# Local attention with channel gating, then a modulated deformable 3x3 convolution

A Trainium2 kernel in raw Bass, and a series of changes to it. Each change is traced through the code, then its result is given.

The kernel gives each engine its own program inside one `nc.Block()`, and only semaphores order them. Normalised images are pooled, projected to queries, keys and values in PSUM, and combined over nine taps with a max-subtracted softmax and a tanh gate; a convolution then yields offsets and masks. Bilinear sampling runs in `sampling`, 72 steps of selection matmuls, hat functions on the scalar and GPSIMD engines, and products on the vector engine. One pass always runs, and further passes run in a register loop when the largest offset exceeds `REACH`. `reach` waits for a plain count in the first pass and for `it * PER[signal] + n` in the later ones.

## The inputs

The reference program's inputs, by name, type and shape:

~~~text
x: float32 [8, 64, 16, 16]
L0_conv_W_qkv: float32 [256, 64]
L0_conv_b_qkv: float32 [256]
L0_conv_W1: float32 [32, 64]
L0_conv_b1: float32 [32]
L0_conv_W2: float32 [64, 32]
L0_conv_b2: float32 [64]
L0_conv_Wp: float32 [64, 64]
L0_conv_bp: float32 [64]
L1_conv_w_om: float32 [108, 64, 3, 3]
L1_conv_b_om: float32 [108]
L1_conv_w_dcn: float32 [64, 64, 3, 3]
~~~

## The kernel

This version passes the check below. Parts that the changes do not touch are left out, as marked.

~~~python
import concourse.bass as bass
from concourse import mybir
from contextlib import ExitStack
B, C, H, W = 8, 64, 16, 16
HW = H * W
HALVES = 2
J = B // HALVES
P = HALVES * C
N = J * HW
ALL = B * HW
TAPS = 9
PH, PW = H + 2, W + 2
HEADS, HD = 8, 8
SCALE = float(HD) ** -0.5
EPS = 1e-5
GC = 2
DG = 4
CG = C // DG
PAIRS = (TAPS + 1) // 2
OM = 3 * DG * TAPS
ND = DG * TAPS
STACK = 3 * ND
STRIP = 4
STRIPS = H // STRIP
WROWS = P // W
REACH = 2
SHIFTS = 5
FIRST_ROW = -(1 + REACH) - WROWS * (SHIFTS // 2)
SROWS = (STRIPS - 1) * STRIP + 2 + WROWS
TROWS = WROWS * (SHIFTS - 1) + SROWS
BANK = 512
OUTS = ALL // BANK
HF = HW // 2
CHUNKS = 3
TC = TAPS // CHUNKS
CONV = [0, 1, 2, 3]
TAPSTEPS = 6
CENTER = SHIFTS // 2
POOL_TAPS = 3
STEPS = 9
T = B * STEPS
RING = 12
HX = 6
LEAD = 4
BLOCKS = 5 * 3
WGROUPS = J * BLOCKS // 4
BY_POOL = (1, 3, 5, 7)
YW = [2 * HW, 2 * HW, HW]
MSLOT = 3 * BANK + 3 * HW
MASKS = {0: {4: 0, 8: 1}, 1: {0: 2, 2: 3, 4: 4, 8: 5}}
CHUNK, VALS = 6, 3
SEL_Y = {1: 0, 3: 1, 7: 2}
FINAL = 5
def bank_of(b):
    blk, kj = divmod(b, 3)
    ki, dp = divmod(blk, 2)
    return ki, dp, kj, 3 * ki + kj
def relu_count(t, pool):
    return sum((k % STEPS in BY_POOL) == pool for k in range(t + 1))
# ... lines 60 to 71 left out
def bass_local_attention_then_deformable_conv(nc, x, cf, wom, sel16, rows16, out):
    fp32, bf16, fp16 = mybir.dt.float32, mybir.dt.bfloat16, mybir.dt.float16
    i32, u16 = mybir.dt.int32, mybir.dt.uint16
    ALU = mybir.AluOpType
    ACT = mybir.ActivationFunctionType
    AX = mybir.AxisListType
    KEPT = [("gnp", P), ("gnd", P), ("ident", P), ("wfin", PAIRS * C), ("fold", C), ("bias", 8), ("table", SHIFTS)]
    ATTENTION = [("wqkv", 4 * P), ("w1", P), ("w2", P), ("wp", P), ("headsum", 2 * 32)]
    with ExitStack() as ctx:
        def sb(name, shape, dt=fp32):
            return ctx.enter_context(nc.sbuf_tensor(name, shape, dt))
        def sem(name):
            return ctx.enter_context(nc.semaphore(name))
        def views(words, *names):
            out_, at = {}, 0
            for key, n in names:
                out_[key] = words[:, at:at + n]
                at += n
            assert at <= words.shape[1], (at, words.shape)
            return out_
# ... lines 92 to 110 left out
        PAD = J * PH * PW
# ... lines 112 to 126 left out
        ATT = [("pooled", N), ("q", N), ("chans", N), ("hidden", N), ("img", PAD), ("kpad", PAD), ("hsum", J * PH * W),
# ... lines 128 to 146 left out
        ps = ctx.enter_context(nc.psum_tensor("ps", [P, 8 * BANK], fp32))
        def bank(i, n=1):
            return ps[:, i * BANK:(i + n) * BANK]
        def images(t, w=HW):
            return t[:, :].rearrange("p (j n) -> p j n", j=J)
        def padded(t):
            return t[:, :].rearrange("p (j r c) -> p j r c", j=J, r=PH)
        def shifted(t, tap):
            return padded(t)[:, :, tap // 3:tap // 3 + H, tap % 3:tap % 3 + W]
        def halfimages(ap, c):
            return grid(ap)[:, 2 * c:2 * c + 2]
        def grid(ap):
            return ap.rearrange("p (j r c) -> p j r c", j=J, r=H)
        def block_diagonal(n):
            return xs[:, n * P:(n + 1) * P]
        def transposed(g, d):
            return bank(g % 4)[0:C].rearrange("p (g d c) -> p g d c", d=2, c=CG)[:, :, d]
        def window_groups(g, d):
            rows = xs[d * C:(d + 1) * C, g * BANK:(g + 1) * BANK]
            return rows.rearrange("p (g d c) -> p g d c", d=2, c=CG)[:, :, d]
        def by_matrix(t, a, dp):
            return t[:, (2 * a + dp) * 2 * P:(2 * a + dp + 1) * 2 * P]
        def mask_columns(t, tap):
            return t[:, tap // 2 * P:(tap // 2 + 1) * P].rearrange("p (d e c) -> p e d c", d=DG, e=2)[:, tap % 2]
        def mask_slice(c, k):
            at = c % 2 * MSLOT
            if k < 3:
                return masks[:, at + k * BANK:at + (k + 1) * BANK]
            return masks[:, at + 3 * BANK + (k - 3) * HW:at + 3 * BANK + (k - 2) * HW]
        def mask_of(i, part):
            c, side_ = divmod(i, 2)
            at = c % 2 * MSLOT
            if part < 2:
                m = masks[:, at:at + 3 * BANK].rearrange("p (k i n) -> p k i n", k=3, i=2)[:, :, side_, part * HF:(part + 1) * HF]
            else:
                m = masks[:, at + 3 * BANK:at + MSLOT].rearrange("p (k i n) -> p k i n", k=3, i=2)[:, :, side_]
            return m.rearrange("p k (s n) -> p s k n", s=2)
        s_x = [sem("s_x0"), sem("s_x1")]
        s_cst, s_wom, s_sel, s_rows = sem("s_cst"), sem("s_wom"), sem("s_sel"), sem("s_rows")
        s_zero = sem("s_zero")
        s_bn = sem("s_bn")
        s_kept, s_bcast, s_byd, s_selxd = sem("s_kept"), sem("s_bcast"), sem("s_byd"), sem("s_selxd")
        s_perm, s_wtap, s_wzero, s_wfin = sem("s_perm"), sem("s_wtap"), sem("s_wzero"), sem("s_wfin")
        s_stats, s_pair, s_eps, s_rstd = sem("s_stats"), sem("s_pair"), sem("s_eps"), sem("s_rstd")
        s_pool, s_qkv, s_ev, s_chans = sem("s_pool"), sem("s_qkv"), sem("s_ev"), sem("s_chans")
        s_up, s_hid, s_down, s_gate = sem("s_up"), sem("s_hid"), sem("s_down"), sem("s_gate")
        s_prod, s_prodpool, s_log, s_dlog, s_exp, s_prob, s_hi, s_lo = (sem(n) for n in (
            "s_prod", "s_prodpool", "s_log", "s_dlog", "s_exp", "s_prob", "s_hi", "s_lo"))
        s_pb, s_pv, s_pbcopy, s_pvpool, s_pvsum, s_att, s_attn, s_proj = (sem(n) for n in (
            "s_pb", "s_pv", "s_pbcopy", "s_pvpool", "s_pvsum", "s_att", "s_attn", "s_proj"))
        s_dve = sem("s_dve")
        s_x2, s_x2seq = sem("s_x2"), sem("s_x2seq")
        s_tall, s_dup0, s_dup1 = sem("s_tall"), sem("s_dup0"), sem("s_dup1")
        s_conv, s_omraw, s_om, s_parts = (sem(n) for n in ("s_conv", "s_omraw", "s_om", "s_parts"))
        s_stack = {k: [sem(f"s_{k}stack{n}") for n in range(len(CONV))] for k in "xym"}
        s_amaxed = sem("s_amaxed")
        s_amax, s_amaxT, s_choice = sem("s_amax"), sem("s_amaxT"), sem("s_choice")
        s_spread, s_minus, s_xszero = sem("s_spread"), sem("s_minus"), sem("s_xszero")
        s_staged, s_ybias = sem("s_staged"), sem("s_ybias")
        s_tr, s_xsa, s_xsd = sem("s_tr"), sem("s_xsa"), sem("s_xsd")
        s_mb, s_mask = sem("s_mb"), sem("s_mask")
        s_sely, s_absy, s_hiy, s_uy, s_loy = (sem(n) for n in ("s_sely", "s_absy", "s_hiy", "s_uy", "s_loy"))
        s_selx, s_absx, s_hxa, s_hxp = (sem(n) for n in ("s_selx", "s_absx", "s_hxa", "s_hxp"))
        s_by, s_mult, s_chunk, s_vals, s_fin, s_acc = (sem(n) for n in (
            "s_by", "s_mult", "s_chunk", "s_vals", "s_fin", "s_acc"))
        s_settled = sem("s_settled")
        s_fold, s_y, s_out = sem("s_fold"), sem("s_y"), sem("s_out")
        PER = {s_selx: T, s_absx: T, s_hxa: relu_count(T - 1, False), s_hxp: relu_count(T - 1, True), s_by: T, s_mult: T,
               s_chunk: CHUNK * B, s_vals: VALS * B, s_fin: B, s_acc: B, s_sely: 3 * B, s_absy: 3 * B, s_hiy: 3 * B,
               s_uy: 3 * B, s_loy: 3 * B, s_mb: CHUNK * len(CONV), s_mask: CHUNK * len(CONV), s_tr: WGROUPS,
               s_xsa: (WGROUPS + 1) // 2, s_xsd: WGROUPS // 2}
        def reach(eng, signal, n, it):
            if not isinstance(it, int):
                eng.wait_ge(signal, it * PER[signal] + n)
            elif n > 0:
                eng.wait_ge(signal, n)
        def settled(eng, it):
            if not isinstance(it, int):
                eng.sem_inc(s_settled, 1)
        QKV = [(0, 0), (1, 0), (0, 1), (1, 1), (3, 0), (3, 1), (2, 0), (2, 1)]
        QK = 4
        BORDER = [2, 0, 3, 1] + list(range(4, TAPS))
        PB = [4, 6, 0]
        block = ctx.enter_context(nc.Block())
        @block.sync
        def _(sp):
            for c in range(2):
                sp.dma_start(xin[:, c * BANK:(c + 1) * BANK], x[:, c * BANK:(c + 1) * BANK]).then_inc(s_x[c], 16)
            sp.dma_start(bcast[:, 2 * DG * P:], sel16["bcast"][:, 3 * DG * P:]).then_inc(s_bcast, 16)
            sp.dma_start(womt[:, :], wom).then_inc(s_wom, 16)
            sp.dma_start(selx.bitcast(u16), sel16["selx"]).then_inc(s_selxd, 16)
            by = sel16["bcast"][:, DG * P:3 * DG * P].rearrange("p (g d a q x) -> p g a q d x", g=2, d=2, a=2, q=2)
            for a in range(2):
                for dp in range(2):
                    for half in range(2):
                        dst = by_matrix(bcast, a, dp)[:, half * P:(half + 1) * P].rearrange("p (d x) -> p d x", d=2)
                        sp.dma_start(dst, by[:, dp, a, half]).then_inc(s_byd, 16)
            sp.dma_start(sely[:, :].bitcast(u16), sel16["sely"]).then_inc(s_sel, 16)
            for k in range(3):
# ... lines 246 to 268 left out
        def _(pool):
            nc.gpsimd.memset(img[:, :], 0.0).then_inc(s_zero, 1)
            nc.gpsimd.memset(hsum[:, :], 0.0).then_inc(s_zero, 1)
            nc.gpsimd.memset(minushalf[:, :], -0.5).then_inc(s_zero, 1)
            nc.gpsimd.memset(kpad[:, :], 0.0).then_inc(s_zero, 1)
            nc.gpsimd.memset(vpad[:, :], 0.0).then_inc(s_zero, 1)
            nc.gpsimd.memset(wb[:, :], 0.0).then_inc(s_wzero, 1)
            nc.gpsimd.memset(dup[0], 0.0).then_inc(s_zero, 1)
            nc.gpsimd.memset(dup[1], 0.0).then_inc(s_zero, 1)
            pool.wait_ge(s_zero, 7)
            pool.wait_ge(s_eps, 1)
            nc.gpsimd.tensor_tensor(rstd[:, :], vareps[:, :], minushalf[:, :], ALU.pow).then_inc(s_rstd, 1)
            pool.wait_ge(s_pool, 2)
            nc.gpsimd.memset(tall[:, :], 0.0).then_inc(s_zero, 1)
            for c in range(2):
                pool.wait_ge(s_ev, 2 + 2 * c)
                for t in range(TAPS - POOL_TAPS, TAPS):
                    nc.gpsimd.tensor_tensor(halfimages(prod[:, t * N:(t + 1) * N], c), halfimages(q[:, :], c),
                                            shifted(kpad, t)[:, 2 * c:2 * c + 2], ALU.mult).then_inc(s_prodpool, 1)
            pool.wait_ge(s_byd, 16 * 8)
            nc.gpsimd.tensor_scalar(minus_by[:, :], bcast[:, 0:2 * DG * P], -1.0, None, ALU.mult).then_inc(s_minus, 1)
            pool.wait_ge(s_log, 2 * TAPS)
            pool.wait_ge(s_down, 2)
            nc.gpsimd.memset(xs[:, :], 0.0).then_inc(s_xszero, 1)
            pool.wait_ge(s_ev, 8)
            for t in range(2):
                pool.wait_ge(s_pbcopy, t + 1)
                nc.gpsimd.tensor_tensor(grid(prod[:, t * N:(t + 1) * N]), grid(prod[:, t * N:(t + 1) * N]),
                                        shifted(vpad, t), ALU.mult).then_inc(s_pvpool, 1)
            pool.wait_ge(s_pvpool, 2)
            nc.gpsimd.tensor_tensor(prod[:, 0:N], prod[:, 0:N], prod[:, N:2 * N], ALU.add).then_inc(s_pvpool, 1)
            pool.wait_ge(s_pv, 6)
            nc.gpsimd.tensor_tensor(prod[:, 6 * N:7 * N], prod[:, 6 * N:7 * N], prod[:, 7 * N:8 * N],
                                    ALU.add).then_inc(s_pvpool, 1)
            pool.wait_ge(s_selxd, 16)
            for dp in range(2):
                for d2 in range(2):
                    at = (2 * dp + d2) * W
                    src = selx.rearrange("p (t c) -> p t c", t=TAPS)[:, :, at:at + W]
                    dst = selx2[:, dp * TAPS * P:(dp + 1) * TAPS * P].rearrange(
                        "p (t d r x) -> p t d r x", t=TAPS, d=2, r=4)[:, :, d2]
                    nc.gpsimd.tensor_copy(dst, src.unsqueeze(2).to_broadcast([STACK + 2, TAPS, 4, W])).then_inc(s_spread, 1)
            pool.wait_ge(s_eps, 2)
            nc.gpsimd.tensor_tensor(rstd[:, :], vareps[:, :], minushalf[:, :], ALU.pow).then_inc(s_rstd, 1)
            def low_y(i, e, hats, it):
                k, w = 3 * i + e, YW[e]
                reach(pool, s_hxp, hats, it)
                d = disty[C:P, k % 2 * BANK:k % 2 * BANK + w]
                hi = haty[i % 2][C:P, e * BANK:e * BANK + w]
                reach(pool, s_hiy, k + 1, it)
                settled(pool, it)
                nc.gpsimd.tensor_scalar(d, d, 1.0, 1.0, ALU.min, ALU.subtract).then_inc(s_uy, 1)
                reach(pool, s_uy, k + 1, it)
                nc.gpsimd.tensor_tensor(hi, d, hi, ALU.add).then_inc(s_loy, 1)
            def minus_hat_x(t, lows, it):
                reach(pool, s_loy, lows, it)
                h = hx[:, t % HX * BANK:(t % HX + 1) * BANK]
                reach(pool, s_absx, t + 1, it)
                settled(pool, it)
                nc.gpsimd.tensor_scalar(h, h, 1.0, 1.0, ALU.min, ALU.subtract).then_inc(s_hxp, 1)
            def sampling(it):
                for e in range(3):
                    low_y(0, e, 0, it)
                for t in range(LEAD):
                    if t in BY_POOL:
                        minus_hat_x(t, 3, it)
                lows = 3
                for t in range(T):
                    i, m = divmod(t, STEPS)
                    if t + LEAD < T and (t + LEAD) % STEPS in BY_POOL:
                        minus_hat_x(t + LEAD, lows, it)
                    if m in SEL_Y and i + 1 < B:
                        low_y(i + 1, SEL_Y[m], relu_count(min(t + LEAD, T - 1), True), it)
                        lows += 1
            sampling(0)
            pool.wait_ge(s_choice, 1)
            passes = pool.value_load(choice[0:1, 0:1], min_val=1, max_val=SHIFTS)
            with pool.If(passes > 1):
                with pool.Fori(1, passes) as it:
                    pool.wait_ge(s_acc, it * B)
                    shift = nc.s_assert_within((it - 1) + it // (CENTER + 1), 0, SHIFTS - 1)
                    nc.gpsimd.tensor_copy(images(staged), images(tall)[:, :, bass.ds(shift * (WROWS * W), SROWS * W)]
                                          ).then_inc(s_staged, 1)
                    sampling(it)
        @block.scalar
        def _(act):
            act.dma_start(kept[:, :], cf[:, 0:kept.shape[1]]).then_inc(s_kept, 16)
            act.dma_start(attw, cf[:, kept.shape[1]:]).then_inc(s_cst, 16)
            act.wait_ge(s_kept, 16)
            act.wait_ge(s_zero, 5)
            nc.scalar.copy(by_tap[:, :].rearrange("p (a d c) -> p a d c", a=2, d=DG),
                           ident.rearrange("p (d a c) -> p a d c", a=2, d=DG)).then_inc(s_perm, 1)
            act.wait_ge(s_wtap, 1)
            act.wait_ge(s_wzero, 1)
            lower, upper = slice(0, C), slice(C, P)
            straight = bank(5)[:, 0:PAIRS * C].rearrange("p (k o) -> p k o", o=C)
            swapped = bank(6)[:, 0:PAIRS * C].rearrange("p (k o) -> p k o", o=C)
            wa3 = wa[:, :].rearrange("p (k o) -> p k o", o=C)
            wb3 = wb[:, :].rearrange("p (k h o) -> p k h o", k=3, h=2)
            nc.scalar.copy(wa3[lower, 0:3:2], straight[lower, 0:2]).then_inc(s_wfin, 1)
            nc.scalar.copy(wa3[lower, 1], swapped[lower, 0]).then_inc(s_wfin, 1)
            nc.scalar.copy(wa3[upper, 0:3:2], straight[upper, 1:3]).then_inc(s_wfin, 1)
            nc.scalar.copy(wa3[upper, 1], swapped[upper, 2]).then_inc(s_wfin, 1)
            nc.scalar.copy(wb3[lower, 0:3:2, 0], straight[lower, 3:5]).then_inc(s_wfin, 1)
            nc.scalar.copy(wb3[lower, 1, 0], swapped[lower, 3]).then_inc(s_wfin, 1)
            nc.scalar.copy(wb3[upper, 0:3:2, 1], swapped[upper, 3:5]).then_inc(s_wfin, 1)
            nc.scalar.copy(wb3[upper, 1, 1], straight[upper, 3]).then_inc(s_wfin, 1)
            def out_of_qkv(n):
                t, c = QKV[n]
                dst = {0: halfimages(q[:, :], c), 1: shifted(kpad, 4)[:, 2 * c:2 * c + 2],
                       2: shifted(vpad, 4)[:, 2 * c:2 * c + 2], 3: halfimages(chans[:, :], c)}[t]
                act.wait_ge(s_qkv, n + 1)
                nc.scalar.activation(dst, bank(2 * t + c).rearrange("p (j r c) -> p j r c", j=2, r=H), ACT.Identity,
                                     bias=bias[:, t:t + 1], scale=1.0 / TAPS).then_inc(s_ev, 1)
            for n in range(QK + 2):
                out_of_qkv(n)
            for k in range(CHUNKS):
                act.wait_ge(s_dlog, k + 1)
                e = dlog[:, k * TC * HF:(k + 1) * TC * HF]
                nc.scalar.activation(e, e, ACT.Exp, scale=SCALE).then_inc(s_exp, 1)
            for n in range(QK + 2, len(QKV)):
                out_of_qkv(n)
            for c in range(2):
                act.wait_ge(s_up, c + 1)
                nc.scalar.activation(hidden[:, c * BANK:(c + 1) * BANK], bank(6 + c), ACT.Relu,
                                     bias=bias[:, 4:5]).then_inc(s_hid, 1)
            act.wait_ge(s_chans, 1)
            for c in range(2):
                act.wait_ge(s_down, c + 1)
                nc.scalar.activation(gate[:, c * BANK:(c + 1) * BANK], bank(6 + c), ACT.Tanh, bias=b2half[:, :],
                                     scale=0.5).then_inc(s_gate, 1)
            for k in range(CHUNKS):
                act.wait_ge(s_prob, k + 1)
                cols = slice(k * TC * HF, (k + 1) * TC * HF)
                nc.scalar.copy(phi[:, cols], dlog[:, cols]).then_inc(s_hi, 1)
            for n in range(2):
                pos = BORDER.index(n)
                act.wait_ge(s_pb, pos + 1)
                nc.scalar.copy(prod[:, n * N:(n + 1) * N], bank(PB[pos % 3], 2)).then_inc(s_pbcopy, 1)
            act.wait_ge(s_tall, J)
            act.wait_ge(s_zero, 7)
            source = images(tall)[C:P, :, -FIRST_ROW * W:(-FIRST_ROW + H) * W].rearrange("p j (r c) -> p j r c", r=H)
            nc.scalar.copy(shifted(dup[1], 4)[0:C], source).then_inc(s_dup1, 1)
            nc.scalar.copy(shifted(dup[1], 3)[C:P], source).then_inc(s_dup1, 1)
            def offsets(n):
                act.wait_ge(s_conv, n + 1)
                if n >= 2:
                    act.wait_ge(s_amaxed, n - 1)
                o = om[:, n % 2 * BANK:(n % 2 + 1) * BANK]
                nc.scalar.activation(o, bank(4 + n % 2 * 2)[0:OM], ACT.Identity, bias=bias[0:OM, 7:8]).then_inc(s_omraw, 1)
                act.wait_ge(s_omraw, n + 1)
                nc.scalar.activation(o[0:ND], o[0:ND], ACT.Tanh, scale=0.5).then_inc(s_om, 1)
            def window_out(g, it):
                reach(act, s_tr, g + 1, it)
                for d in range(2):
                    ins = nc.scalar.copy(window_groups(g, d), transposed(g, d))
                ins.then_inc(s_xsa, 1)
            def mask_out(c, k, src, it):
                reach(act, s_mb, CHUNK * c + k + 1, it)
                if c >= 2:
                    reach(act, s_vals, VALS * 2 * (c - 1), it)
                nc.scalar.copy(mask_slice(c, k), src[:, 0:BANK if k < 3 else HW]).then_inc(s_mask, 1)
            def distance_y(i, e, it):
                k, w = 3 * i + e, YW[e]
                reach(act, s_sely, k + 1, it)
                reach(act, s_loy, k - 1, it)
                d = disty[:, k % 2 * BANK:k % 2 * BANK + w]
                nc.scalar.activation(d, bank(7)[:, 0:w], ACT.Abs, bias=ybias[:, :]).then_inc(s_absy, 1)
                reach(act, s_absy, k + 1, it)
                reach(act, s_by, STEPS * (i - 1), it)
                nc.scalar.activation(haty[i % 2][:, e * BANK:e * BANK + w], d, ACT.Relu, bias=1.0,
                                     scale=-1.0).then_inc(s_hiy, 1)
            def distance_x(t, it):
                h = hx[:, t % HX * BANK:(t % HX + 1) * BANK]
                reach(act, s_selx, t + 1, it)
                reach(act, s_mult, t - HX + 1, it)
                nc.scalar.activation(h, bank(5), ACT.Abs).then_inc(s_absx, 1)
                if t % STEPS not in BY_POOL:
                    reach(act, s_absx, t + 1, it)
                    nc.scalar.activation(h, h, ACT.Relu, bias=1.0, scale=-1.0).then_inc(s_hxa, 1)
            def sampling(it):
                for t in range(T):
                    i, m = divmod(t, STEPS)
                    if t + LEAD < T:
                        distance_x(t + LEAD, it)
                    if m in SEL_Y and i + 1 < B:
                        distance_y(i + 1, SEL_Y[m], it)
                    if m in MASKS[i % 2] and i // 2 + 1 < len(CONV):
                        mask_out(i // 2 + 1, MASKS[i % 2][m], bank(7), it)
# ... lines 458 to 494 left out
        def _(dve):
            chain = [0]
            def link(ins):
                chain[0] += 1
                ins.then_inc(s_dve, 1)
                dve.wait_ge(s_dve, chain[0])
            def norm_stats(src, j):
                for i in (j, j + 1):
                    nc.vector.bn_stats(halfstat[:, 6 * i:6 * i + 6], src[:, i * HW:(i + 1) * HW]).then_inc(s_bn, 1)
                n = bn[0] = bn[0] + 2
                dve.wait_ge(s_bn, n)
                for i in (j, j + 1):
                    nc.vector.bn_aggr(meanvar[:, 2 * i:2 * i + 2], halfstat[:, 6 * i:6 * i + 6]).then_inc(s_stats, 1)
            def norm(src, n):
                dve.wait_ge(s_pair, n)
                link(nc.vector.tensor_copy(pair[:, :], bank(7)[:, 0:4 * J]))
                gap = pair[:, 2 * J:4 * J].rearrange("p (j s) -> p j s", s=2)[:, :, 0]
                var = pair[:, 0:2 * J].rearrange("p (j s) -> p j s", s=2)[:, :, 1]
                link(nc.vector.tensor_tensor(gap2[:, :], gap, gap, ALU.mult))
                nc.vector.scalar_tensor_tensor(vareps[:, :], gap2[:, :], EPS, var, ALU.add, ALU.add).then_inc(s_eps, 1)
                dve.wait_ge(s_rstd, n)
            def normalise(dst, src, j, rows=slice(0, P)):
                return nc.vector.tensor_scalar(dst, grid(src[:, :])[rows, j], pair[rows, 2 * j:2 * j + 1],
                                               rstd[rows, j:j + 1], ALU.subtract, ALU.mult)
# ... lines 519 to 527 left out
            for c in range(2):
                im = padded(img)[:, 2 * c:2 * c + 2]
                hs = hsum[:, :].rearrange("p (j r c) -> p j r c", j=J, r=PH)[:, 2 * c:2 * c + 2]
                mid = hs[:, :, 1:H + 1, :]
                po = halfimages(pooled[:, :], c)
                link(nc.vector.tensor_tensor(mid, im[:, :, 1:H + 1, 0:W], im[:, :, 1:H + 1, 1:W + 1], ALU.add))
                link(nc.vector.tensor_tensor(mid, mid, im[:, :, 1:H + 1, 2:W + 2], ALU.add))
                link(nc.vector.tensor_tensor(po, hs[:, :, 0:H, :], hs[:, :, 1:H + 1, :], ALU.add))
                nc.vector.tensor_tensor(po, po, hs[:, :, 2:H + 2, :], ALU.add).then_inc(s_pool, 1)
            dve.wait_ge(s_kept, 16)
            nc.vector.tensor_scalar(b2half[:, :], bias[:, 5:6], 0.5, None, ALU.mult).then_inc(s_chans, 1)
            for c in range(2):
                dve.wait_ge(s_ev, 2 + 2 * c)
                for t in range(TAPS - POOL_TAPS):
                    nc.vector.tensor_tensor(halfimages(prod[:, t * N:(t + 1) * N], c), halfimages(q[:, :], c),
                                            shifted(kpad, t)[:, 2 * c:2 * c + 2], ALU.mult).then_inc(s_prod, 1)
            dve.wait_ge(s_log, 2 * TAPS)
            logits = ps[:, 0:TAPS * HF].rearrange("p (t n) -> p t n", t=TAPS)
            d3 = dlog[:, :].rearrange("p (t n) -> p t n", t=TAPS)
            link(nc.vector.tensor_reduce(lmax[:, :], logits.rearrange("p t n -> p n t"), AX.X, ALU.max))
            for k in range(CHUNKS):
                taps = slice(k * TC, (k + 1) * TC)
                nc.vector.tensor_tensor(d3[:, taps], logits[:, taps], lmax[:, :].unsqueeze(1).to_broadcast([P, TC, HF]),
                                        ALU.subtract).then_inc(s_dlog, 1)
            dve.wait_ge(s_exp, CHUNKS)
            link(nc.vector.tensor_reduce(den[:, :], d3.rearrange("p t n -> p n t"), AX.X, ALU.add))
            link(nc.vector.reciprocal(den[:, :], den[:, :]))
            for k in range(CHUNKS):
                taps = slice(k * TC, (k + 1) * TC)
                nc.vector.tensor_tensor(d3[:, taps], d3[:, taps], den[:, :].unsqueeze(1).to_broadcast([P, TC, HF]),
                                        ALU.mult).then_inc(s_prob, 1)
            for k in range(CHUNKS):
                dve.wait_ge(s_hi, k + 1)
                cols = slice(k * TC * HF, (k + 1) * TC * HF)
                dve.wait_ge(s_prob, k + 1)
                nc.vector.tensor_tensor(plo[:, cols], dlog[:, cols], phi[:, cols], ALU.subtract).then_inc(s_lo, 1)
            dve.wait_ge(s_ev, 8)
            def pv_sum(a, b, n):
                dve.wait_ge(s_pv, n)
                nc.vector.tensor_tensor(prod[:, a * N:(a + 1) * N], prod[:, a * N:(a + 1) * N],
                                        prod[:, b * N:(b + 1) * N], ALU.add).then_inc(s_pvsum, 1)
            for t in range(2, TAPS):
                pos = BORDER.index(t)
                dve.wait_ge(s_pb, pos + 1)
                nc.vector.tensor_tensor(grid(prod[:, t * N:(t + 1) * N]), grid(bank(PB[pos % 3], 2)),
                                        shifted(vpad, t), ALU.mult).then_inc(s_pv, 1)
                if t in (3, 5):
                    pv_sum(t - 1, t, t - 1)
            dve.wait_ge(s_gate, 2)
            link(nc.vector.tensor_scalar(gate[:, :], gate[:, :], 0.5, 1.5, ALU.mult, ALU.add))
            for c in range(2):
                dve.wait_ge(s_att, c + 1)
                cols = slice(c * BANK, (c + 1) * BANK)
                nc.vector.tensor_tensor(att[:, cols], bank(2 + c), gate[:, cols], ALU.mult).then_inc(s_attn, 1)
            for c in range(2):
                cols = slice(c * BANK, (c + 1) * BANK)
                dve.wait_ge(s_proj, c + 1)
                nc.vector.scalar_tensor_tensor(x2[:, cols], bank(c), bias[:, 6:7], xin[:, cols], ALU.add,
                                               ALU.add).then_inc(s_x2, 1)
            for c in range(2):
                dve.wait_ge(s_x2, c + 1)
# ... lines 589 to 602 left out
            def offset_parts(n):
# ... lines 604 to 611 left out
                link(nc.vector.tensor_copy(part[1], rest))
                nc.vector.tensor_tensor(part[2], rest, part[1], ALU.subtract).then_inc(s_parts, 1)
                nc.vector.tensor_reduce(amax[:, n:n + 1], o, AX.X, ALU.max,
                                        apply_absolute_value=True).then_inc(s_amaxed, 1)
            def window_out(g, it):
                reach(dve, s_tr, g + 1, it)
                for d in range(2):
                    ins = nc.vector.tensor_copy(window_groups(g, d), transposed(g, d))
                ins.then_inc(s_xsd, 1)
            def multiply(t, it):
# ... lines 622 to 635 left out
                nc.vector.tensor_tensor(four, rows, cols.unsqueeze(2).to_broadcast([P, 2, 2, HW]),
                                        ALU.mult).then_inc(s_mult, 1)
            def values(i, part, it):
                reach(dve, s_chunk, CHUNK * i + 2 * part + 2, it)
# ... lines 640 to 646 left out
                dst = vals[:, part * w:(part + 1) * w].rearrange("p (s k n) -> p s k n", s=2, k=3)
                nc.vector.tensor_tensor(dst, sums, mask_of(i, part), ALU.mult).then_inc(s_vals, 1)
            def accumulate(i, it):
                reach(dve, s_fin, i + 1, it)
                a = acc[:, i * HW:(i + 1) * HW]
                if isinstance(it, int):
                    nc.vector.tensor_copy(a, bank(7)[:, 0:HW]).then_inc(s_acc, 1)
                else:
                    nc.vector.tensor_tensor(a, bank(7)[:, 0:HW], a, ALU.add).then_inc(s_acc, 1)
            def farthest():
                dve.wait_ge(s_amaxT, 1)
                link(nc.vector.tensor_reduce(far[0:1, 0:1], bank(6)[0:1, 0:OM], AX.X, ALU.max))
                link(nc.vector.tensor_scalar(far[0:1, 1:2], far[0:1, 0:1], float(REACH), float(SHIFTS - 1), ALU.is_gt,
                                             ALU.mult))
                nc.vector.tensor_scalar(choice[0:1, 0:1], far[0:1, 1:2], 1.0, None, ALU.add).then_inc(s_choice, 1)
            def sampling(it):
                for t in range(T):
                    i, m = divmod(t, STEPS)
                    multiply(t, it)
                    if m == 8:
                        values(i, 0, it)
                    if m == 1 and i:
                        values(i - 1, 1, it)
                    if m == 3 and i:
                        values(i - 1, 2, it)
                    if m == FINAL + 1 and i:
                        accumulate(i - 1, it)
                    if t == 3 and isinstance(it, int):
                        farthest()
                values(B - 1, 1, it)
                values(B - 1, 2, it)
                accumulate(B - 1, it)
# ... lines 679 to 686 left out
            for n in (2, 3):
                offset_parts(n)
            dve.wait_ge(s_amaxed, len(CONV))
            nc.vector.tensor_reduce(amax[:, len(CONV):], amax[:, 0:len(CONV)], AX.X, ALU.max).then_inc(s_amax, 1)
            sampling(0)
            dve.wait_ge(s_choice, 1)
# ... lines 693 to 703 left out
            def sums(c, rows):
                return acc[rows, :].rearrange("p (h j n) -> p j h n", h=HALVES, j=J)[:, c]
            link(nc.vector.tensor_tensor(sums(last, slice(0, C)), sums(last, slice(0, C)), sums(last, slice(C, P)), ALU.add))
            for n, c in enumerate([last] + list(range(last))):
# ... lines 708 to 710 left out
                xc = x2seq[:, c * BANK:(c + 1) * BANK].rearrange("p (h n) -> p h n", h=HALVES)
                nc.vector.scalar_tensor_tensor(xc, src, 0.0, xc, ALU.max, ALU.add).then_inc(s_y, 1)
        @block.tensor
        def _(pe):
            def pair_stats(n):
                pe.wait_ge(s_stats, n * J)
                nc.tensor.matmul(bank(7)[:, 0:2 * J], gnp, meanvar[:, :], start=True, stop=True)
                nc.tensor.matmul(bank(7)[:, 2 * J:4 * J], gnd, meanvar[:, :], start=True, stop=True).then_inc(s_pair, 1)
            def dense(dst, w, src, c, signal):
                nc.tensor.matmul(bank(dst + c), w, src[:, c * BANK:(c + 1) * BANK], start=True, stop=True).then_inc(signal, 1)
            def keep_warm(products):
                for _ in range(products):
                    nc.tensor.matmul(bank(3), ident, kept[:, 0:BANK], start=True, stop=True)
            pe.wait_ge(s_kept, 16)
            pair_stats(1)
            pe.wait_ge(s_perm, 1)
            nc.tensor.matmul(bank(5)[:, 0:PAIRS * C], by_tap[:, :], cst["wfin"], start=True, stop=True)
            nc.tensor.matmul(bank(6)[0:C, 0:PAIRS * C], by_tap[:, C:P], cst["wfin"], start=True, stop=True)
            nc.tensor.matmul(bank(6)[C:P, 0:PAIRS * C], by_tap[:, 0:C], cst["wfin"], start=True, stop=True).then_inc(s_wtap, 1)
            keep_warm(2)
            pe.wait_ge(s_cst, 16)
            def qkv(t, c):
                pe.wait_ge(s_pool, c + 1)
                dense(2 * t, cst["wqkv"][:, t * P:(t + 1) * P], pooled, c, s_qkv)
            for t, c in QKV[:QK]:
                qkv(t, c)
            pe.wait_ge(s_ev, QK)
            def logits(t, c, n):
                if t < TAPS - POOL_TAPS:
                    pe.wait_ge(s_prod, n)
                else:
                    pe.wait_ge(s_prodpool, n)
                for part in range(2):
                    for j in (2 * c, 2 * c + 1):
                        ins = nc.tensor.matmul(ps[32 * j:32 * j + 32, t * HF:(t + 1) * HF],
                                               cst["headsum"][:, 32 * part:32 * part + 32],
# ... lines 747 to 757 left out
            for c in range(2):
                pe.wait_ge(s_ev, QK + 1 + c)
                dense(6, cst["w1"], chans, c, s_up)
            for c in range(2):
                pe.wait_ge(s_hid, c + 1)
                dense(6, cst["w2"], hidden, c, s_down)
            keep_warm(2)
            pe.wait_ge(s_ev, len(QKV))
            pe.wait_ge(s_gate, 2)
            pe.wait_ge(s_bcast, 16)
            def pv_total(t, signal, count):
                pe.wait_ge(signal, count)
                for c in range(2):
                    ins = nc.tensor.matmul(bank(2 + c), ident, prod[:, t * N + c * BANK:][:, 0:BANK],
                                           start=(t == 2), stop=(t == 6))
                    if t == 6:
                        ins.then_inc(s_att, 1)
# ... lines 775 to 813 left out
            def windows(g, src, first_row, it):
# ... lines 815 to 820 left out
                for k in range(4):
                    j, w = divmod(4 * g + k, BLOCKS)
                    row = first_row + w // 3 * STRIP + w % 3
                    ins = nc.tensor.transpose(bank(g % 4)[0:C, k * P:(k + 1) * P],
                                              images(src)[:, j, row * W:(row + STRIP) * W], ident)
                ins.then_inc(s_tr, 1)
            def spread_mask(c, k, dst, it):
                if isinstance(it, int) and k == 0:
                    pe.wait_ge(s_stack["m"][c], 16 * 3)
                src = stack["m"][:, c * BANK:(c + 1) * BANK]
                if k < 3:
                    nc.tensor.matmul(dst, selm[:, k * P:(k + 1) * P], src, start=True, stop=True).then_inc(s_mb, 1)
                    return
                w = selm[:, 3 * P + (k - 3) * C:3 * P + (k - 2) * C]
                for half in range(2):
                    ins = nc.tensor.matmul(dst[half * C:(half + 1) * C, 0:HW], w,
                                           src.rearrange("p (i h n) -> p h i n", i=2, h=2)[:, half], start=True, stop=True)
                ins.then_inc(s_mb, 1)
            def select_y(i, e, it):
                if isinstance(it, int) and e == 0 and i % 2 == 0:
                    pe.wait_ge(s_stack["y"][i // 2], 16 * 3)
                for k in range(YW[e] // HW):
                    p = 2 * e + k
                    ins = nc.tensor.matmul(bank(7)[:, k * HW:(k + 1) * HW], sely[:, p * P:(p + 1) * P],
                                           stack["y"][:, i * HW:(i + 1) * HW], start=True, stop=True)
                ins.then_inc(s_sely, 1)
            def select_x(t, it):
# ... lines 848 to 851 left out
                for k in range(2):
                    ki, dp, kj, tap = bank_of(2 * m + k)
                    at = (dp * TAPS + tap) * P
                    ins = nc.tensor.matmul(bank(5)[:, k * HW:(k + 1) * HW], selx2[:, at:at + P],
                                           stack["x"][:, i * HW:(i + 1) * HW], start=True, stop=True)
                ins.then_inc(s_selx, 1)
            def spread_y(t, it):
                i, m = divmod(t, STEPS)
# ... lines 860 to 871 left out
            def sampled(i, b, half, s):
                at = (2 * STEPS * i + b) % (2 * RING) * BANK
                return smp[:, at:at + 3 * BANK].rearrange("p (k q s n) -> p q s k n", k=3, q=2, s=STRIPS)[:, half, s]
            def window_of(i, row, ki, dp):
                h, j = divmod(i, J)
                n = j * BLOCKS + row * 3 + ki
                return block_diagonal(n)[:, h * C + dp * 32:h * C + dp * 32 + 32]
# ... lines 879 to 912 left out
                def upper(h, kj, start):
                    return nc.tensor.matmul(out_[h].rearrange("p (s n) -> p s n", s=STRIPS), wa[:, kj * C:(kj + 1) * C],
                                            both[:, kj], start=start, stop=False, skip_group_check=True)
                def below(h, kj, top, stop=False):
                    at = (2 * kj + top) * C
                    return nc.tensor.matmul(out_[h][:, top * HF:(top + 1) * HF].rearrange("p (s n) -> p s n", s=2),
                                            wb[:, at:at + C], lower[:, kj], start=False, stop=stop, skip_group_check=True)
# ... lines 920 to 928 left out
            def bank7_free(i, m, it):
                kind, n = seventh(i, m)
                reach(pe, {"y": s_absy, "f": s_acc, "m": s_mask}[kind], n, it)
            def sampling(it):
                for t in range(T):
                    i, m = divmod(t, STEPS)
                    if t + 1 < T:
                        spread_y(t + 1, it)
                    if t + LEAD < T:
                        select_x(t + LEAD, it)
                    if t == 2 and isinstance(it, int):
                        pe.wait_ge(s_amax, 1)
                        nc.tensor.matmul(bank(6)[0:1, 0:OM], amax[:, len(CONV):], ident[0:OM, 0:OM], start=True,
                                         stop=True).then_inc(s_amaxT, 1)
                    if m >= 6:
                        if i == 0 and m == 8 and isinstance(it, int):
                            pe.wait_ge(s_choice, 1)
                        upper_taps(i, m - 6, it)
                    if i and m == 0:
                        upper_taps(i - 1, 3, it)
                    if i and m in (1, 2):
                        lower_taps(i - 1, m - 1, it)
                    if m in SEL_Y and i + 1 < B:
                        bank7_free(i, m, it)
                        select_y(i + 1, SEL_Y[m], it)
                    if m in MASKS[i % 2] and i // 2 + 1 < len(CONV):
                        bank7_free(i, m, it)
                        spread_mask(i // 2 + 1, MASKS[i % 2][m], bank(7), it)
                    if m == FINAL and i:
                        bank7_free(i, m, it)
                        final(i - 1, it)
                upper_taps(B - 1, 3, it)
                lower_taps(B - 1, 0, it)
                lower_taps(B - 1, 1, it)
                bank7_free(B, FINAL, it)
                final(B - 1, it)
# ... lines 965 to 1035 left out
def _layout(a):
    import numpy as np
    def diag(w):
        o = np.zeros((HALVES * w.shape[0], HALVES * w.shape[1]), np.float32)
        for h in range(HALVES):
            o[h * w.shape[0]:(h + 1) * w.shape[0], h * w.shape[1]:(h + 1) * w.shape[1]] = w
        return np.pad(o, ((0, P - o.shape[0]), (0, P - o.shape[1])))
    def rows(v):
        v = np.concatenate([v] * HALVES)
        return np.pad(v, (0, P - v.shape[0]))
# ... lines 1046 to 1068 left out
    table = np.tile([-float(WROWS) * (s - CENTER) for s in (2, 0, 1, 3, 4)], (P, 1))
# ... lines 1070 to 1102 left out
    def bf16_bits(v):
        return (v.astype(np.float32).view(np.uint32) >> 16).astype(np.uint16)
# ... lines 1105 to 1113 left out
def kernel(**inputs):
# ... lines 1115 to 1119 left out
    d = {k: nc.dram_tensor("in_" + k, v.shape, mybir.dt.from_np(v.dtype), kind="ExternalInput").ap() for k, v in arrays.items()}
    out = nc.dram_tensor("out", (C, ALL), mybir.dt.float32, kind="ExternalOutput").ap()
# ... lines 1122 to 1128 left out
~~~

## The check

Each version is built for the chip and then run in the instruction-level simulator with its race detector on. The run must end, and the outputs must be finite and agree with the reference within bounds. A version can fail by a data race (a PSUM bank conflict among them), a semaphore race, a deadlock, NaN or inf, wrong values, a read of memory that it has not written, or a refusal by the build. The simulator fills memory that was never written with NaN and refuses most reads of bytes that still belong to an earlier tile.

## Change 1, to the kernel above

~~~diff
--- before.py
+++ after.py
@@ -206,14 +206,14 @@
         s_tr, s_xsa, s_xsd = sem("s_tr"), sem("s_xsa"), sem("s_xsd")
         s_mb, s_mask = sem("s_mb"), sem("s_mask")
         s_sely, s_absy, s_hiy, s_uy, s_loy = (sem(n) for n in ("s_sely", "s_absy", "s_hiy", "s_uy", "s_loy"))
-        s_selx, s_absx, s_hxa, s_hxp = (sem(n) for n in ("s_selx", "s_absx", "s_hxa", "s_hxp"))
+        s_selx, s_absx, s_hxa, s_hxp, s_nearx = (sem(n) for n in ("s_selx", "s_absx", "s_hxa", "s_hxp", "s_nearx"))
         s_by, s_mult, s_chunk, s_vals, s_fin, s_acc = (sem(n) for n in (
             "s_by", "s_mult", "s_chunk", "s_vals", "s_fin", "s_acc"))
         s_settled = sem("s_settled")
         s_fold, s_y, s_out = sem("s_fold"), sem("s_y"), sem("s_out")
         PER = {s_selx: T, s_absx: T, s_hxa: relu_count(T - 1, False), s_hxp: relu_count(T - 1, True), s_by: T, s_mult: T,
                s_chunk: CHUNK * B, s_vals: VALS * B, s_fin: B, s_acc: B, s_sely: 3 * B, s_absy: 3 * B, s_hiy: 3 * B,
-               s_uy: 3 * B, s_loy: 3 * B, s_mb: CHUNK * len(CONV), s_mask: CHUNK * len(CONV), s_tr: WGROUPS,
+               s_uy: 2 * 3 * B, s_nearx: relu_count(T - 1, True), s_loy: 3 * B, s_mb: CHUNK * len(CONV), s_mask: CHUNK * len(CONV), s_tr: WGROUPS,
                s_xsa: (WGROUPS + 1) // 2, s_xsd: WGROUPS // 2}
         def reach(eng, signal, n, it):
             if not isinstance(it, int):
@@ -317,15 +317,21 @@
                 hi = haty[i % 2][C:P, e * BANK:e * BANK + w]
                 reach(pool, s_hiy, k + 1, it)
                 settled(pool, it)
-                nc.gpsimd.tensor_scalar(d, d, 1.0, 1.0, ALU.min, ALU.subtract).then_inc(s_uy, 1)
-                reach(pool, s_uy, k + 1, it)
+                nc.gpsimd.tensor_scalar(d, d, 1.0, 0.0, ALU.min, ALU.max).then_inc(s_uy, 1)
+                reach(pool, s_uy, 2 * k + 1, it)
+                settled(pool, it)
+                nc.gpsimd.tensor_scalar(d, d, -1.0, 1.0, ALU.add, ALU.mult).then_inc(s_uy, 1)
+                reach(pool, s_uy, 2 * k + 2, it)
                 nc.gpsimd.tensor_tensor(hi, d, hi, ALU.add).then_inc(s_loy, 1)
             def minus_hat_x(t, lows, it):
                 reach(pool, s_loy, lows, it)
                 h = hx[:, t % HX * BANK:(t % HX + 1) * BANK]
                 reach(pool, s_absx, t + 1, it)
                 settled(pool, it)
-                nc.gpsimd.tensor_scalar(h, h, 1.0, 1.0, ALU.min, ALU.subtract).then_inc(s_hxp, 1)
+                nc.gpsimd.tensor_scalar(h, h, 1.0, 0.0, ALU.min, ALU.max).then_inc(s_nearx, 1)
+                reach(pool, s_nearx, relu_count(t, True), it)
+                settled(pool, it)
+                nc.gpsimd.tensor_scalar(h, h, -1.0, 1.0, ALU.add, ALU.mult).then_inc(s_hxp, 1)
             def sampling(it):
                 for e in range(3):
                     low_y(0, e, 0, it)
~~~

The change splits the GPSIMD min-and-subtract in `low_y` and in `minus_hat_x` into a clamp and an add, with `s_uy` counted twice per call and a new semaphore `s_nearx` between the halves of `minus_hat_x`. Two things are to be checked: whether every wait on `s_uy` and `s_nearx` matches the increments made per pass under `PER`, and whether each pair of instructions still leaves min(value, 1) - 1 in `d` and `h`.

`low_y` runs three times before the loop of `sampling`, then at steps 1, 3 and 7 for each of seven further images: 24 calls, with `k` counting 0 to 23 in call order. Each call increments `s_uy` twice, 48 per pass, and `PER` holds `2 * 3 * B`, which is 48. Call `k` waits for `2 * k + 1` after its first half and `2 * k + 2` after its second, exactly the increments made by then. `minus_hat_x` runs on four of nine steps, 32 calls in ascending `t`. `relu_count(t, True)` is the ordinal of the call, and `PER` gives `s_nearx` 32 as well.

`d` and `h` come from `ACT.Abs`, so they are never negative and `ALU.max` with 0.0 alters nothing: the first half leaves min(value, 1). The second half adds -1.0 and multiplies by 1.0, which gives min(value, 1) - 1. A wait on the first half's own increment stands between the two. `s_loy` and `s_hxp` are still raised once per call, by the last instruction, so their readers see finished values.

Verdict: it passes the check.

Result: the version passed the check.

## Change 2, to the kernel above

~~~diff
--- before.py
+++ after.py
@@ -188,7 +188,7 @@
         s_kept, s_bcast, s_byd, s_selxd = sem("s_kept"), sem("s_bcast"), sem("s_byd"), sem("s_selxd")
         s_perm, s_wtap, s_wzero, s_wfin = sem("s_perm"), sem("s_wtap"), sem("s_wzero"), sem("s_wfin")
         s_stats, s_pair, s_eps, s_rstd = sem("s_stats"), sem("s_pair"), sem("s_eps"), sem("s_rstd")
-        s_pool, s_qkv, s_ev, s_chans = sem("s_pool"), sem("s_qkv"), sem("s_ev"), sem("s_chans")
+        s_pool, s_qkv, s_qps, s_ev, s_chans = sem("s_pool"), sem("s_qkv"), sem("s_qps"), sem("s_ev"), sem("s_chans")
         s_up, s_hid, s_down, s_gate = sem("s_up"), sem("s_hid"), sem("s_down"), sem("s_gate")
         s_prod, s_prodpool, s_log, s_dlog, s_exp, s_prob, s_hi, s_lo = (sem(n) for n in (
             "s_prod", "s_prodpool", "s_log", "s_dlog", "s_exp", "s_prob", "s_hi", "s_lo"))
@@ -224,6 +224,7 @@
             if not isinstance(it, int):
                 eng.sem_inc(s_settled, 1)
         QKV = [(0, 0), (1, 0), (0, 1), (1, 1), (3, 0), (3, 1), (2, 0), (2, 1)]
+        QKV_BANK = {0: 6, 1: 4, 2: 4, 3: 6}
         QK = 4
         BORDER = [2, 0, 3, 1] + list(range(4, TAPS))
         PB = [4, 6, 0]
@@ -361,8 +362,8 @@
             act.wait_ge(s_wtap, 1)
             act.wait_ge(s_wzero, 1)
             lower, upper = slice(0, C), slice(C, P)
-            straight = bank(5)[:, 0:PAIRS * C].rearrange("p (k o) -> p k o", o=C)
-            swapped = bank(6)[:, 0:PAIRS * C].rearrange("p (k o) -> p k o", o=C)
+            straight = bank(1)[:, 0:PAIRS * C].rearrange("p (k o) -> p k o", o=C)
+            swapped = bank(2)[:, 0:PAIRS * C].rearrange("p (k o) -> p k o", o=C)
             wa3 = wa[:, :].rearrange("p (k o) -> p k o", o=C)
             wb3 = wb[:, :].rearrange("p (k h o) -> p k h o", k=3, h=2)
             nc.scalar.copy(wa3[lower, 0:3:2], straight[lower, 0:2]).then_inc(s_wfin, 1)
@@ -373,14 +374,23 @@
             nc.scalar.copy(wb3[lower, 1, 0], swapped[lower, 3]).then_inc(s_wfin, 1)
             nc.scalar.copy(wb3[upper, 0:3:2, 1], swapped[upper, 3:5]).then_inc(s_wfin, 1)
             nc.scalar.copy(wb3[upper, 1, 1], straight[upper, 3]).then_inc(s_wfin, 1)
+            def out_of_q(c):
+                act.wait_ge(s_qkv, 2 * c + 1)
+                nc.scalar.activation(bank(6 + c), bank(6 + c), ACT.Identity, bias=bias[:, 0:1],
+                                     scale=1.0 / TAPS).then_inc(s_qps, 1)
+                out_of_qkv(2 * c + 1)
+                act.wait_ge(s_qps, c + 1)
+                nc.scalar.copy(q[:, c * BANK:(c + 1) * BANK], bank(6 + c)).then_inc(s_ev, 1)
             def out_of_qkv(n):
                 t, c = QKV[n]
-                dst = {0: halfimages(q[:, :], c), 1: shifted(kpad, 4)[:, 2 * c:2 * c + 2],
+                dst = {1: shifted(kpad, 4)[:, 2 * c:2 * c + 2],
                        2: shifted(vpad, 4)[:, 2 * c:2 * c + 2], 3: halfimages(chans[:, :], c)}[t]
                 act.wait_ge(s_qkv, n + 1)
-                nc.scalar.activation(dst, bank(2 * t + c).rearrange("p (j r c) -> p j r c", j=2, r=H), ACT.Identity,
+                nc.scalar.activation(dst, bank(QKV_BANK[t] + c).rearrange("p (j r c) -> p j r c", j=2, r=H), ACT.Identity,
                                      bias=bias[:, t:t + 1], scale=1.0 / TAPS).then_inc(s_ev, 1)
-            for n in range(QK + 2):
+            for c in range(2):
+                out_of_q(c)
+            for n in range(QK, QK + 2):
                 out_of_qkv(n)
             for k in range(CHUNKS):
                 act.wait_ge(s_dlog, k + 1)
@@ -724,14 +734,14 @@
             pe.wait_ge(s_kept, 16)
             pair_stats(1)
             pe.wait_ge(s_perm, 1)
-            nc.tensor.matmul(bank(5)[:, 0:PAIRS * C], by_tap[:, :], cst["wfin"], start=True, stop=True)
-            nc.tensor.matmul(bank(6)[0:C, 0:PAIRS * C], by_tap[:, C:P], cst["wfin"], start=True, stop=True)
-            nc.tensor.matmul(bank(6)[C:P, 0:PAIRS * C], by_tap[:, 0:C], cst["wfin"], start=True, stop=True).then_inc(s_wtap, 1)
+            nc.tensor.matmul(bank(1)[:, 0:PAIRS * C], by_tap[:, :], cst["wfin"], start=True, stop=True)
+            nc.tensor.matmul(bank(2)[0:C, 0:PAIRS * C], by_tap[:, C:P], cst["wfin"], start=True, stop=True)
+            nc.tensor.matmul(bank(2)[C:P, 0:PAIRS * C], by_tap[:, 0:C], cst["wfin"], start=True, stop=True).then_inc(s_wtap, 1)
             keep_warm(2)
             pe.wait_ge(s_cst, 16)
             def qkv(t, c):
                 pe.wait_ge(s_pool, c + 1)
-                dense(2 * t, cst["wqkv"][:, t * P:(t + 1) * P], pooled, c, s_qkv)
+                dense(QKV_BANK[t], cst["wqkv"][:, t * P:(t + 1) * P], pooled, c, s_qkv)
             for t, c in QKV[:QK]:
                 qkv(t, c)
             pe.wait_ge(s_ev, QK)
~~~

The change moves the `qkv` outputs to `QKV_BANK` and the `by_tap` products to banks 1 and 2, and scales the query in place in PSUM before copying it to `q`. Two things are to be checked: whether every PSUM bank is read out before its next product is written, and whether `s_ev` at `2 + 2 * c` still means that `q` and `kpad` are complete for half `c`.

The `by_tap` products go to banks 1 and 2, and `straight` and `swapped` name those two. `logits` next writes there: 9 * 128 columns of `ps`, banks 0 to 2. It follows `pe.wait_ge(s_ev, QK)`, and the eight copies precede `out_of_q` on the scalar queue, which the Trainium skill's PSUM page calls strict FIFO. The four `qkv` products take banks 6, 4, 7, 5. Bank 7's statistics go to `pair` through `link`, and `normalise` needs `pair` ahead of the sums that raise `s_pool`. The products for `t` 3 and 2 reuse banks 6, 7 and 4, 5 after the same wait; its four increments are two key activations and two copies to `q`, the last reads of those four banks.

`out_of_q(c)` waits for `s_qkv` at `2 * c + 1`, which is query `c`, and scales it in place. `out_of_qkv(2 * c + 1)` then reads bank `4 + c` into `kpad` and brings `s_ev` to `2 * c + 1`. The copy, behind `s_qps`, fills half `c` of `q`, 512 columns, and brings `s_ev` to `2 + 2 * c`. Both `q` and `kpad` are complete for half `c` at that count.

Verdict: it passes the check.

Result: the version passed the check.

## Change 3, on top of change 2

~~~diff
--- before.py
+++ after.py
@@ -362,8 +362,8 @@
             act.wait_ge(s_wtap, 1)
             act.wait_ge(s_wzero, 1)
             lower, upper = slice(0, C), slice(C, P)
-            straight = bank(1)[:, 0:PAIRS * C].rearrange("p (k o) -> p k o", o=C)
-            swapped = bank(2)[:, 0:PAIRS * C].rearrange("p (k o) -> p k o", o=C)
+            straight = bank(5)[:, 0:PAIRS * C].rearrange("p (k o) -> p k o", o=C)
+            swapped = bank(6)[:, 0:PAIRS * C].rearrange("p (k o) -> p k o", o=C)
             wa3 = wa[:, :].rearrange("p (k o) -> p k o", o=C)
             wb3 = wb[:, :].rearrange("p (k h o) -> p k h o", k=3, h=2)
             nc.scalar.copy(wa3[lower, 0:3:2], straight[lower, 0:2]).then_inc(s_wfin, 1)
@@ -549,7 +549,8 @@
             for c in range(2):
                 dve.wait_ge(s_ev, 2 + 2 * c)
                 for t in range(TAPS - POOL_TAPS):
-                    nc.vector.tensor_tensor(halfimages(prod[:, t * N:(t + 1) * N], c), halfimages(q[:, :], c),
+                    nc.vector.tensor_tensor(halfimages(prod[:, t * N:(t + 1) * N], c),
+                                            bank(6 + c).rearrange("p (j r c) -> p j r c", j=2, r=H),
                                             shifted(kpad, t)[:, 2 * c:2 * c + 2], ALU.mult).then_inc(s_prod, 1)
             dve.wait_ge(s_log, 2 * TAPS)
             logits = ps[:, 0:TAPS * HF].rearrange("p (t n) -> p t n", t=TAPS)
~~~

The change points `straight` and `swapped` at banks 5 and 6, and makes the vector engine's logit products read the query from `bank(6 + c)` in place of `q`. Two things are to be checked: whether `bank(6 + c)` keeps the scaled query until the last of these reads, and whether `straight` and `swapped` name the banks into which the `by_tap` products are written.

The vector engine's products wait for `s_ev` at `2 + 2 * c`. By then the query has been scaled in `bank(6 + c)` and the copy into `q`, which makes that very increment, has read it. The scalar engine issues its eight weight copies ahead of `out_of_q`, however, so the second place is reached before any of these reads.

The tensor engine writes `bank(1)[:, 0:PAIRS * C]` and the two halves of `bank(2)`, and the last of these matmuls raises `s_wtap`. The scalar engine waits for `s_wtap` and `s_wzero`, then runs `nc.scalar.copy(wa3[lower, 0:3:2], straight[lower, 0:2])`, which now reads columns 0 to 127 of bank 5 on 64 partitions. Up to `s_wtap` the tensor program has touched banks 7, 1 and 2 only. Bank 5 gets its first product from `qkv(1, 1)`, the fourth, behind `keep_warm(2)`, `s_cst` and `s_pool` at 2. The first copy therefore reads PSUM that nothing has written, and the copies from `swapped` aim at bank 6 in the same way, with no wait on `qkv(0, 0)`.

Verdict: it reads memory that it has not written, or goes out of bounds.

Result: the version read memory that it had not written, or went out of bounds.

~~~text
RuntimeError: Attempt to read data for psum tensor ps (id: 1) accessed memory that's uninitialized
~~~
